# A change to a kernel

A Trainium2 kernel in raw Bass. Each change is traced through the code before it is run; then its result is given, and at the end why.

## The inputs

From the reference program:

~~~python
kernel_name = 'mk_conv_attn_hybrid_d4_conv_nchw256_r4_b38b8c'
~~~

The reference program's inputs, by name, type and shape:

~~~text
x: float32 [8, 64, 32, 32]
L0_conv_ln_g: float32 [12, 64]
L0_conv_ln_b: float32 [12, 64]
L0_conv_proj_w: float32 [12, 64, 64]
L0_conv_proj_b: float32 [12, 64]
L0_conv_convf_w: float32 [12, 64, 64]
L0_conv_convf_b: float32 [12, 64]
L0_conv_convb_w: float32 [12, 64, 64]
L0_conv_convb_b: float32 [12, 64]
L0_conv_dbc_w: float32 [12, 64, 64]
L0_conv_dtp_w: float32 [12, 64, 32]
L0_conv_dtp_b: float32 [12, 64]
L0_conv_A_log: float32 [12, 64, 16]
L0_conv_D_param: float32 [12, 64]
L1_conv_wq: float32 [16, 64, 3, 3]
L1_conv_bq: float32 [16]
L1_conv_wk: float32 [16, 64, 3, 3]
L1_conv_bk: float32 [16]
L1_conv_wv: float32 [64, 64, 3, 3]
L1_conv_bv: float32 [64]
L1_conv_fc1_w: float32 [4, 64]
L1_conv_fc1_b: float32 [4]
L1_conv_fc2_w: float32 [64, 4]
L1_conv_fc2_b: float32 [64]
L1_conv_fuse_w: float32 [64, 128, 1, 1]
L1_conv_fuse_b: float32 [64]
L2_attn_W: float32 [64, 64]
L2_ffn_W_gat: float32 [64, 16]
L2_ffn_att_src: float32 [4, 4]
L2_ffn_att_dst: float32 [4, 4]
L2_ffn_b_gat: float32 [16]
L2_ffn_ln_gamma: float32 [16]
L2_ffn_ln_beta: float32 [16]
L2_ffn_W1: float32 [4, 64, 128]
L2_ffn_b1: float32 [4, 128]
L2_ffn_W2: float32 [4, 128, 64]
L2_ffn_b2: float32 [4, 64]
L2_ffn_edge_index: int32 [2, 262144]
L3_attn_W0: float32 [64, 64]
L3_attn_b0: float32 [64]
L3_attn_Ws: float32 [64, 16]
L3_attn_bs: float32 [16]
L3_attn_Wqkv: float32 [64, 768]
L3_attn_bqkv: float32 [768]
L3_attn_Wout: float32 [256, 64]
L3_attn_bout: float32 [64]
L3_ffn_gate_w: float32 [64, 16]
L3_ffn_gate_b: float32 [16]
L3_ffn_w1: float32 [16, 64, 128]
L3_ffn_w2: float32 [16, 64, 128]
L3_ffn_w3: float32 [16, 128, 64]
~~~

## The kernel

This version passes the check below. Parts that the changes do not touch are left out, as marked.

~~~python
P = 128
B, C, H, W = 8, 64, 32, 32
L = H * W
PAIRS = B // 2
LAYERS = 12
NST = 16
RANK = 32
HALF = 512
TOK = B * L
TILES = TOK // P
PER = L // P
W_PROJ, W_CF, W_CB = 0, 128, 256
# ... lines 13 to 30 left out
    def after(self, name, turn=0):
# ... lines 32 to 34 left out
def ssm_stage(nc, x_in, params, consts, selectors, c_rows, x_sb):
# ... lines 36 to 49 left out
    with ExitStack() as ctx:
        def sb(name, shape, dt=fp32):
            return ctx.enter_context(nc.sbuf_tensor(name, shape, dt))
# ... lines 53 to 74 left out
        loaded, par_loaded, a_ready, carried = (sem(n) for n in ("loaded", "par_loaded", "a_ready", "carried"))
# ... lines 76 to 92 left out
        with nc.Block() as block:
# ... lines 94 to 458 left out
            def _(dve):
# ... lines 460 to 471 left out
                def gate(t):
# ... lines 473 to 491 left out
                with dve.Fori(0, TURNS - 1) as it:
                    for j in range(SHIFT, SHIFT + STEPS):
                        position(it, j, False)
                        if j == STEPS + 1:
                            gate(it)
                for j in range(SHIFT, STEPS):
                    position(TURNS - 1, j, True)
                gate(TURNS - 1)
# ... lines 500 to 508 left out
def conv_stage(nc, weights, consts, m_rows, x_sb, t_sb, search):
# ... lines 510 to 512 left out
    ALU, ACT, AX = mybir.AluOpType, mybir.ActivationFunctionType, mybir.AxisListType.X
# ... lines 514 to 516 left out
    ROWS = HALF // W
# ... lines 518 to 551 left out
    with ExitStack() as ctx:
        def sb(name, shape, dt=fp32):
            return ctx.enter_context(nc.sbuf_tensor(name, shape, dt))
# ... lines 555 to 570 left out
        E = [sb(f"E{k}", [P, L]) for k in range(4)]
# ... lines 572 to 579 left out
        loaded, zeroed = sem("loaded"), sem("zeroed")
# ... lines 581 to 592 left out
        with nc.Block() as block:
# ... lines 594 to 622 left out
            def _(pe):
# ... lines 624 to 659 left out
                def taps(q, group, tap):
# ... lines 661 to 666 left out
                    last = M(conv_ps[n % 2][:, :], cw[:, cols + tap * P:cols + (tap + 1) * P], window(tap, half * ROWS, ROWS),
# ... lines 668 to 887 left out
def norm_stage(nc, links, turn, t_sb, tn_sb, tag):
# ... lines 889 to 891 left out
    ALU, ACT, AX = mybir.AluOpType, mybir.ActivationFunctionType, mybir.AxisListType.X
# ... lines 893 to 926 left out
def graph_attn_stage(nc, w_strips, w_plain, consts, m_rows, tn_sb, t_sb, search):
# ... lines 928 to 930 left out
    ALU, ACT, AX = mybir.AluOpType, mybir.ActivationFunctionType, mybir.AxisListType.X
# ... lines 932 to 962 left out
    with ExitStack() as ctx:
        def sb(name, shape, dt=fp32):
            return ctx.enter_context(nc.sbuf_tensor(name, shape, dt))
# ... lines 966 to 977 left out
        E = [sb(f"g_E{k}", [P, 2, HALF]) for k in range(4)]
# ... lines 979 to 985 left out
        loaded, ones_set, folded = sem("g_loaded"), sem("g_ones"), sem("g_folded")
# ... lines 987 to 1187 left out
def project_stage(nc, links, call, weight, bias_rows, consts, tn_sb, tnT_sb, out_sb, tag):
# ... lines 1189 to 1192 left out
    E = out_sb.shape[2]
    TURNS, BANKS = TILES // (2 * GROUP), 4
    loaded, turned, kept, spread, projected, stored = links
# ... lines 1196 to 1260 left out
def top2_stage(nc, logits, tag):
# ... lines 1262 to 1264 left out
    ALU, ACT, AX = mybir.AluOpType, mybir.ActivationFunctionType, mybir.AxisListType.X
    E = logits.shape[2]
# ... lines 1267 to 1269 left out
        top, pos, g1, g2 = (ctx.enter_context(nc.sbuf_tensor(tag + n, [P, 2, TILES], fp32)) for n in ("_top", "_pos", "_g1", "_g2"))
# ... lines 1271 to 1320 left out
def expert_stage(nc, w_in, w_gate, w_out, consts, gate_rows, gates, tnT_sb, t_sb, tag):
# ... lines 1322 to 1325 left out
    E = gates.shape[2]
# ... lines 1327 to 1332 left out
    with ExitStack() as ctx:
        def sb(name, shape):
            return ctx.enter_context(nc.sbuf_tensor(tag + name, shape, fp32))
# ... lines 1336 to 1339 left out
        w1, wout = sb("_w1", [P, E, P]), sb("_wout", [P, E, C])
# ... lines 1341 to 1352 left out
        loaded, lifted, gates_turned, gates_kept, rows_stored = (
            sem(n) for n in ("_loaded", "_lifted", "_gates_turned", "_gates_kept", "_rows_stored"))
# ... lines 1355 to 1359 left out
        with nc.Block() as block:
            @block.sync
            def _(sp):
# ... lines 1363 to 1365 left out
                sp.dma_start(wout[:, :, :], w_out).then_inc(loaded, 16)
# ... lines 1367 to 1378 left out
            def _(pe):
# ... lines 1380 to 1387 left out
                def out_of(s, e, span):
# ... lines 1389 to 1391 left out
                    for a in range(2):
                        last = M(psO[span % 2][a * C:(a + 1) * C, :], wout[:, e, :], hid[s % 2][a][:, :],
# ... lines 1394 to 1479 left out
def slice_attn_stage(nc, weights, consts, tn_sb, t_sb):
# ... lines 1481 to 1484 left out
    ALU, ACT, AX = mybir.AluOpType, mybir.ActivationFunctionType, mybir.AxisListType.X
# ... lines 1486 to 1491 left out
        def sb(name, shape):
            return ctx.enter_context(nc.sbuf_tensor("s_" + name, shape, fp32))
# ... lines 1494 to 1517 left out
        loaded, ones_set = sem("loaded"), sem("ones")
# ... lines 1519 to 1699 left out
EDGES = 262144
FAN = 64
ECOLS = EDGES // P
# ... lines 1703 to 1709 left out
def sort_stage(nc, edges, consts, src_d, keep_d, pen_d, first_d, leaves_d, branches_d, roots_d, target0_d):
# ... lines 1711 to 1715 left out
    with ExitStack() as ctx:
        def sb(name, shape, dt=fp32):
            return ctx.enter_context(nc.sbuf_tensor("o_" + name, shape, dt))
# ... lines 1719 to 1721 left out
        es, ed = sb("es", [P, ECOLS], i32), sb("ed", [P, ECOLS], i32)
        f1, f2 = sb("f1", [P, ECOLS]), sb("f2", [P, ECOLS])
        key = [sb("key0", [P, ECOLS]), sb("key1", [P, ECOLS])]
        edge_col = sb("edge_col", [P, 2], i32)
        es2 = sb("es2", [P, ECOLS // FAN], i32)
        ps = ctx.enter_context(nc.psum_tensor("o_ps", [P, ECOLS], fp32))
        loaded, link, turned, copied, shifted, placed, stored = (
            sem(n) for n in ("loaded", "link", "turned", "copied", "shifted", "placed", "stored"))
        apart, last_of = sem("apart"), sem("last_of")
        BLOCKS = ECOLS // P
# ... lines 1732 to 1747 left out
        with nc.Block() as block:
            @block.sync
            def _(sp):
# ... lines 1751 to 1755 left out
                sp.dma_start(edge_col[1:P, 0:1], ed[0:P - 1, ECOLS - 1:ECOLS]).then_inc(placed, 16)
# ... lines 1757 to 1759 left out
                sp.dma_start(roots_d, ed[1:P:2, ECOLS - 1:ECOLS]).then_inc(stored, 16)
# ... lines 1761 to 1786 left out
            def _(dve):
# ... lines 1788 to 1805 left out
                for n, (kind, at) in enumerate(steps):
# ... lines 1807 to 1812 left out
                    elif kind == "flip" and at == COL_BITS:
                        half = ECOLS // 2
# ... lines 1815 to 1837 left out
                V.tensor_copy(es2[:, :], ed[:, FAN - 1:ECOLS:FAN]).then_inc(last_of, 1)
                dve.wait_ge(placed, 16)
                after(V.tensor_tensor(f1[:, 1:ECOLS], ed[:, 1:ECOLS], ed[:, 0:ECOLS - 1], ALU.is_equal))
# ... lines 1841 to 1845 left out
def graph_tables(nc):
# ... lines 1847 to 1851 left out
    return {
        "src": dram("src", (P, ECOLS), i32), "keep": dram("keep", (P, ECOLS), fp32), "pen": dram("pen", (P, ECOLS), fp32),
        "first": dram("first", (P, ECOLS), fp32), "target0": dram("target0", (P, 1), i32),
# ... lines 1855 to 1864 left out
GATES = 4
HEADS_G = 4
HE = HEADS_G * GATES
ROW_T = HE + HEADS_G
ROW_O = 2 * HEADS_G + HE
CHUNK = 32
CHUNKS = ECOLS // CHUNK
GOTS = 4
class EndSearch:
    def __init__(self, nc, ctx, found, tables):
# ... lines 1875 to 1877 left out
        def sb(name, shape, dt=fp32):
            return ctx.enter_context(nc.sbuf_tensor("s_" + name, shape, dt))
# ... lines 1880 to 1885 left out
        self.count, self.base, self.end, self.begin = (sb(n, [P, TILES]) for n in ("count", "base", "end", "begin"))
        self.end_i, self.begin_i = sb("end_i", [P, TILES], i32), sb("begin_i", [P, TILES], i32)
        self.empty, self.row, self.col = (sb(n, [P, TILES]) for n in ("empty", "row", "col"))
        self.zero = sb("zero", [P, ECOLS])
# ... lines 1890 to 1917 left out
    def _count(self, dve, keys):
        from concourse import mybir
        V, ALU = self.nc.vector, mybir.AluOpType
        self._link(dve, V.tensor_tensor(self.under[:, :, :], keys,
                                        self.node[:, :].unsqueeze(2).broadcast_to([P, TILES, FAN]), ALU.is_le))
        self._link(dve, V.reduce_sum(self.count[:, :], self.under[:, :, :], mybir.AxisListType.X))
    def _descend(self, dve):
        from concourse import mybir
        V, ALU = self.nc.vector, mybir.AluOpType
        self._link(dve, V.tensor_scalar(self.count[:, :], self.count[:, :], float(FAN - 1), None, ALU.min))
    def first_level(self, dve):
        V = self.nc.vector
# ... lines 1930 to 1937 left out
        V, ALU = self.nc.vector, mybir.AluOpType
# ... lines 1939 to 1946 left out
        V, ALU = self.nc.vector, mybir.AluOpType
# ... lines 1948 to 1965 left out
        self._link(dve, V.tensor_tensor(self.col[:, :], self.col[:, :], self.row[:, :], ALU.is_ge))
        self._link(dve, V.tensor_tensor(self.empty[:, :], self.empty[:, :], self.row[:, :], ALU.add))
        self._link(dve, V.scalar_tensor_tensor(self.carry_idx[:, :], self.col[:, :], 2.0 * OUTSIDE, self.empty[:, :],
                                               ALU.mult, ALU.add))
    def shift(self, sp):
        sp.wait_ge(self.shifted, 1)
        sp.dma_start(self.begin[1:P, :], self.end[0:P - 1, :]).then_inc(self.shifted, 16)
        sp.dma_start(self.begin[0:1, 1:TILES], self.end[P - 1:P, 0:TILES - 1]).then_inc(self.shifted, 16)
def graph_stage(nc, att_rows, feat, tables, experts, tnT_sb, y_all, x, found):
    import concourse.bass as bass
    from concourse import mybir
    from contextlib import ExitStack
    fp32, i32 = mybir.dt.float32, mybir.dt.int32
    ALU, ACT, AX = mybir.AluOpType, mybir.ActivationFunctionType, mybir.AxisListType.X
    Off = bass.IndirectOffsetOnAxis
    node_tbl, target_tbl, place_tbl, edge_tbl, carry_tbl = (
        tables[n] for n in ("node", "target", "place", "edge", "carry"))
    scores = x["scores"]
    def whole(t):
        return t[tuple([slice(None)] * len(t.shape))]
    with ExitStack() as outer:
        def keep_sb(name, shape, dt=fp32):
            return outer.enter_context(nc.sbuf_tensor("r_" + name, shape, dt))
        row = keep_sb("row", [P, TILES, ROW_T])
        adst = keep_sb("adst", [P, TILES, HEADS_G])
        att = keep_sb("att", [P, 5 * HE])
        end_idx, start_idx, carry_idx, places_filled = found
        state = keep_sb("state", [P, ROW_O])
        ad0 = keep_sb("ad0", [P, HEADS_G])
        with ExitStack() as ctx:
            def sb(name, shape, dt=fp32):
                return ctx.enter_context(nc.sbuf_tensor("n_" + name, shape, dt))
            def sem(name):
                return ctx.enter_context(nc.semaphore("n_" + name))
            prod = sb("prod", [P, TILES, HE])
            t0 = sb("t0", [P, 1], i32)
            loaded, zeroed, link, rows_out, spread = (
                sem(n) for n in ("loaded", "zeroed", "link", "rows_out", "spread"))
            with nc.Block() as block:
                NODE_ROWS = 5
                @block.sync
                def _(sp):
                    sp.dma_start(whole(att), att_rows).then_inc(loaded, 16)
                    sp.dma_start(t0[:, :], x["target0"]).then_inc(loaded, 16)
                    sp.wait_ge(link, NODE_ROWS)
                    sp.dma_start(node_tbl.rearrange("(i p) f -> p i f", p=P), whole(row)).then_inc(rows_out, 16)
                    sp.dma_start(target_tbl.rearrange("(i p) f -> p i f", p=P), whole(adst)).then_inc(rows_out, 16)
                @block.gpsimd
                def _(pool):
                    nc.gpsimd.memset(ad0[:, :], 0.0).then_inc(zeroed, 1)
                    pool.wait_ge(zeroed, 1)
                    pool.wait_ge(loaded, 32)
                    pool.wait_ge(rows_out, 32)
                    nc.gpsimd.indirect_dma_start(out=ad0[:, :], out_offset=None, in_=target_tbl,
                                                 in_offset=Off(ap=t0[:, 0:1], axis=0),
                                                 bounds_check=NODES - 1, oob_is_err=False).then_inc(spread, 16)
                    pool.wait_ge(places_filled, 64)
                    for i in range(TILES):
                        nc.gpsimd.indirect_dma_start(out=place_tbl, out_offset=Off(ap=start_idx[:, i:i + 1], axis=0),
                                                     in_=adst[:, i, :], in_offset=None,
                                                     bounds_check=EDGES - 1, oob_is_err=False).then_inc(spread, 16)
                    pool.wait_ge(spread, 16 * (TILES + 1))
                @block.vector
                def _(dve):
                    V = nc.vector
                    count = [0]
                    def link_(ins):
                        ins.then_inc(link, 1)
                        count[0] += 1
                        dve.wait_ge(link, count[0])
                    dve.wait_ge(loaded, 32)
                    def att_sum(out, at):
                        link_(V.tensor_tensor(whole(prod), whole(feat), att[:, at * HE:(at + 1) * HE].unsqueeze(1).broadcast_to([P, TILES, HE]), ALU.mult))
                        link_(V.tensor_reduce(out, prod[:, :, :].rearrange("p i (h e) -> p i h e", h=HEADS_G), AX, ALU.add))
                    att_sum(adst[:, :, :], 1)
                    att_sum(row[:, :, HE:ROW_T], 0)
                    link_(V.tensor_copy(row[:, :, 0:HE], whole(feat)))
                    assert count[0] == NODE_ROWS
        with ExitStack() as ctx:
            def sb(name, shape, dt=fp32):
                return ctx.enter_context(nc.sbuf_tensor("g2_" + name, shape, dt))
            def sem(name):
                return ctx.enter_context(nc.semaphore("g2_" + name))
            keep, pen = sb("keep", [P, ECOLS]), sb("pen", [P, ECOLS])
            tgt = sb("tgt", [P, ECOLS, HEADS_G])
            gate, spare = sb("gate", [P, GOTS + 1]), sb("spare", [P, 4])
            idx = [sb(f"idx{k}", [P, CHUNK], i32) for k in range(GOTS)]
            got = [sb(f"got{k}", [P, CHUNK, ROW_T]) for k in range(GOTS)]
            out = [sb(f"out{k}", [P, CHUNK, ROW_O]) for k in range(2)]
            e = sb("e", [P, HEADS_G, CHUNK + 1])
            banks = [ctx.enter_context(nc.psum_tensor(f"g2_{n}", [P, HALF], fp32)) for n in ("penx", "m", "w_ps")]
# ... lines 2057 to 2063 stand in the diff
            gathered, idx_here = ([sem(f"{n}{k}") for k in range(GOTS)] for n in ("gathered", "idx_here"))
            consumed, exps, written = sem("consumed"), sem("exps"), [sem("written0"), sem("written1")]
            pen_ready, copied_out, targets_ready, kept = sem("pen_ready"), sem("copied_out"), sem("targets_ready"), sem("kept")
            DVE_STEPS = Steps("e leaky m w r0 r1 mkeep msg sums")
            edge_v = edge_tbl.rearrange("(p c) f -> p (c f)", p=P)
            def columns(a):
                return a.rearrange("p a c -> p (a c)")
            assert CHUNKS == GATES * (TILES // GROUP)
            win, wout = sb("win", [C, GATES, P]), sb("wout", [P, GATES, C])
            b1, b2 = sb("b1", [P, GATES]), sb("b2", [P, GATES, C])
            tokens, hid = sb("tokens", [C, HALF]), sb("hid", [P, HALF])
            ps_h = ctx.enter_context(nc.psum_tensor("g2_ps_h", [P, HALF], fp32))
            ps_y = ctx.enter_context(nc.psum_tensor("g2_ps_y", [P, HALF], fp32))
            w_loaded, tok_ready, h_ready, hid_ready, y_ready, y_kept = (
                sem(n) for n in ("w_loaded", "tok_ready", "h_ready", "hid_ready", "y_ready", "y_kept"))
            with nc.Block() as block:
                @block.sync
                def _(sp):
                    for dst, given in zip((win, wout, b1, b2), experts):
                        sp.dma_start(whole(dst), given).then_inc(w_loaded, 16)
                    for k in range(GOTS):
                        sp.dma_start(idx[k][:, :], x["src"][:, k * CHUNK:(k + 1) * CHUNK]).then_inc(idx_here[k], 16)
                    sp.dma_start(keep[:, :], x["keep"]).then_inc(loaded, 16)
                    sp.dma_start(pen[:, :], x["pen"]).then_inc(loaded, 16)
                    sp.dma_start(whole(tgt), place_tbl.rearrange("(p c) h -> p c h", p=P)).then_inc(loaded, 16)
                    for k in range(2):
                        sp.dma_start(spare[:, 2 * k:2 * k + 2], x["first"][:, 0:2]).then_inc(written[k], 16)
                    with sp.Fori(0, CHUNKS // 2) as pair:
                        for k in range(2):
                            c = pair * 2 + k
                            sp.wait_ge(copied_out, c * 2 + 4)
                            sp.dma_start(edge_v[:, bass.ds(c * (CHUNK * ROW_O), CHUNK * ROW_O)],
                                         out[k][:, :, :].rearrange("p c f -> p (c f)")).then_inc(written[k], 16)
                    for k in range(2):
                        sp.wait_ge(written[k], 16 * (CHUNKS // 2) + 16)
                    for k in range(GOTS):
                        sp.wait_ge(idx_here[k], 16 * (CHUNKS // GOTS) + 16)
                @block.gpsimd
                def _(pool):
                    nc.gpsimd.memset(gate[:, :], 0.0).then_inc(opened, 1)
                    with pool.Fori(0, CHUNKS // GOTS) as lap:
                        for k in range(GOTS):
                            pool.wait_ge(opened, lap * GOTS + k + 1)
                            pool.wait_ge(idx_here[k], lap * 16 + 16)
                            nc.gpsimd.tensor_tensor(gate[:, k:k + 1], gate[:, GOTS:GOTS + 1], gate[:, GOTS:GOTS + 1], ALU.add).then_inc(opened, 1)
                            for j in range(CHUNK):
                                nc.gpsimd.indirect_dma_start(out=got[k][:, j, :], out_offset=None, in_=node_tbl,
                                                             in_offset=Off(ap=idx[k][:, j:j + 1], axis=0)).then_inc(gathered[k], 16)
                @block.tensor
                def _(pe):
                    pe.wait_ge(w_loaded, 64)
                    with pe.Fori(0, CHUNKS // GATES) as turn:
                        for ex in range(GATES):
                            c = turn * GATES + ex
                            if ex == 0:
                                pe.wait_ge(tok_ready, turn + 1)
                            pe.wait_ge(hid_ready, c + 1)
                            nc.tensor.matmul(ps_h[:, :], win[:, ex, :], tokens[:, :], start=True, stop=True).then_inc(h_ready, 1)
                            pe.wait_ge(hid_ready, c + 2)
                            pe.wait_ge(y_kept, c + 1)
                            for g in range(GROUP):
                                last = nc.tensor.matmul(ps_y[:, g * C:(g + 1) * C], hid[:, g * P:(g + 1) * P], wout[:, ex, :],
                                                        start=True, stop=True)
                            last.then_inc(y_ready, 1)
                @block.scalar
                def _(act):
                    act.wait_ge(w_loaded, 64)
                    A = nc.scalar.activation
                    def spread_penalty(cols):
                        A(penx[:, :, 1:CHUNK + 1], pen[:, cols].unsqueeze(1).broadcast_to([P, HEADS_G, CHUNK]),
                          ACT.Copy).then_inc(pen_ready, 1)
                    A(hid[:, 0:1], b1[:, 0:1], ACT.Copy).then_inc(hid_ready, 1)
                    act.wait_ge(loaded, 48)
                    act.wait_ge(y_kept, 1)
                    spread_penalty(slice(0, CHUNK))
                    with act.Fori(0, CHUNKS // GATES) as turn:
                        for ex in range(GATES):
                            c, k, g, pair = turn * GATES + ex, ex % 2, ex % GOTS, turn * (GATES // 2) + ex // 2
                            if ex == 0:
                                act.wait_ge(y_kept, c + 1)
                                A(tokens[:, :], tnT_sb[:, bass.ds(turn * HALF, HALF)], ACT.Copy).then_inc(tok_ready, 1)
                            act.wait_ge(link, DVE_STEPS.after("r1", c))
                            A(w_ps[:, :, 0:CHUNK], w[:, :, :], ACT.Exp).then_inc(exps, 1)
                            A(X[:, 0:HEADS_G, 1:CHUNK + 1], w[:, :, :], ACT.Exp).then_inc(exps, 1)
                            A(R[:, 0:HEADS_G, 1:CHUNK + 1], r[:, :, :], ACT.Exp).then_inc(exps, 1)
                            A(R[:, HEADS_G:ROWS, 1:CHUNK + 1].rearrange("p (h e) c -> p h e c", h=HEADS_G),
                              r[:, :, :].unsqueeze(2).broadcast_to([P, HEADS_G, GATES, CHUNK]), ACT.Exp).then_inc(exps, 1)
                            spread_penalty(bass.ds(((c + 1) % CHUNKS) * CHUNK, CHUNK))
                            act.wait_ge(link, DVE_STEPS.after("sums", c))
                            act.wait_ge(written[k], pair * 16 + 16)
                            A(out[k][:, :, 0:HEADS_G].rearrange("p c h -> p h c"), m[:, :, 1:CHUNK + 1], ACT.Copy).then_inc(copied_out, 1)
                            A(out[k][:, :, HEADS_G:ROW_O].rearrange("p c f -> p f c"), O[:, :, 1:CHUNK + 1],
                              ACT.Copy).then_inc(copied_out, 1)
                            act.wait_ge(consumed, c + GOTS + 1)
                            nc.scalar.dma_start(idx[g][:, :], x["src"][:, bass.ds(((c + GOTS) % CHUNKS) * CHUNK, CHUNK)]
                                                ).then_inc(idx_here[g], 16)
                            act.wait_ge(y_kept, c + 1)
                            act.wait_ge(h_ready, c + 1)
                            A(hid[:, :], ps_h[:, :], ACT.Gelu, bias=b1[:, ex:ex + 1]).then_inc(hid_ready, 1)
                @block.vector
                def _(dve):
                    V = nc.vector
                    dve.wait_ge(loaded, 48)
                    V.memset(e[:, :, 0:1], -BIG).then_inc(kept, 1)
                    V.memset(X[:, :, 0:1], 0.0).then_inc(consumed, GOTS)
                    V.memset(R[:, :, 0:1], 0.0).then_inc(link, 1)
                    V.memset(penx[:, :, 0:1], -GUARD).then_inc(copied_out, 2)
                    for h in range(HEADS_G):
                        row_t = tgt[:, :, h:h + 1].rearrange("p c o -> p (c o)")
                        V.tensor_tensor_scan(row_t, keep[:, :], row_t, ad0[:, h:h + 1], ALU.mult, ALU.add).then_inc(targets_ready, 1)
                    dve.wait_ge(kept, 1)
                    dve.wait_ge(copied_out, 2)
                    dve.wait_ge(targets_ready, HEADS_G)
                    dve.wait_ge(link, 1)
                    dve.wait_ge(consumed, GOTS)
                    dve.wait_ge(w_loaded, 64)
                    V.memset(state[:, 0:1], 0.0).then_inc(y_kept, 1)
                    dve.wait_ge(y_kept, 1)
                    with dve.Fori(0, CHUNKS // GATES) as turn:
                        for ex in range(GATES):
                            c, g = turn * GATES + ex, ex % GOTS
                            cols = bass.ds(c * CHUNK, CHUNK)
                            def own(name):
                                dve.wait_ge(link, DVE_STEPS.after(name, c))
                            dve.wait_ge(gathered[g], turn * (16 * CHUNK) + 16 * CHUNK)
                            V.tensor_tensor(e[:, :, 1:CHUNK + 1], tgt[:, cols, :].rearrange("p c h -> p h c"),
                                            got[g][:, :, HE:ROW_T].rearrange("p c h -> p h c"), ALU.add).then_inc(link, 1)
                            own("e")
                            V.scalar_tensor_tensor(e[:, :, 1:CHUNK + 1], e[:, :, 1:CHUNK + 1], 0.2, e[:, :, 1:CHUNK + 1],
                                                   ALU.mult, ALU.max).then_inc(link, 1)
                            own("leaky")
                            dve.wait_ge(pen_ready, c + 1)
                            dve.wait_ge(copied_out, c * 2 + 2)
                            V.tensor_tensor_scan(columns(m[:, :, :]), columns(penx[:, :, :]), columns(e[:, :, :]),
                                                 -BIG, ALU.add, ALU.max).then_inc(link, 1)
                            own("m")
                            V.tensor_tensor(w[:, :, :], e[:, :, 1:CHUNK + 1], m[:, :, 1:CHUNK + 1], ALU.subtract).then_inc(link, 1)
                            V.tensor_tensor(r[:, :, :], pen[:, cols].unsqueeze(1).broadcast_to([P, HEADS_G, CHUNK]),
                                            m[:, :, 1:CHUNK + 1], ALU.subtract).then_inc(link, 1)
                            own("r0")
                            V.tensor_tensor(r[:, :, :], r[:, :, :], m[:, :, 0:CHUNK], ALU.add).then_inc(link, 1)
                            V.tensor_copy(e[:, :, 0:1], m[:, :, CHUNK:CHUNK + 1]).then_inc(link, 1)
                            dve.wait_ge(exps, c * 4 + 1)
                            V.tensor_tensor(X[:, HEADS_G:ROWS, 1:CHUNK + 1].rearrange("p (h e) c -> p h e c", h=HEADS_G),
                                            got[g][:, :, 0:HE].rearrange("p c (h e) -> p h e c", h=HEADS_G),
                                            w_ps[:, :, 0:CHUNK].unsqueeze(2).broadcast_to([P, HEADS_G, GATES, CHUNK]),
                                            ALU.mult).then_inc(link, 1)
                            own("msg")
                            dve.wait_ge(exps, c * 4 + 4)
                            V.tensor_tensor_scan(columns(O[:, :, :]), columns(R[:, :, :]), columns(X[:, :, :]),
                                                 0.0, ALU.mult, ALU.add).then_inc(link, 1)
                            own("sums")
                            V.tensor_copy(X[:, :, 0:1], O[:, :, CHUNK:CHUNK + 1]).then_inc(consumed, 1)
                            dve.wait_ge(consumed, c + GOTS + 1)
                            dve.wait_ge(y_ready, c + 1)
                            V.tensor_tensor(y_all[:, bass.ds(turn * GROUP, GROUP), ex * C:(ex + 1) * C],
                                            ps_y[:, 0:GROUP * C].rearrange("p (g c) -> p g c", g=GROUP),
                                            b2[:, ex, :].unsqueeze(1).broadcast_to([P, GROUP, C]), ALU.add).then_inc(y_kept, 1)
                    V.tensor_copy(state[:, 0:HEADS_G], e[:, :, 0]).then_inc(kept, 1)
                    V.tensor_copy(state[:, HEADS_G:ROW_O], X[:, :, 0]).then_inc(kept, 1)
                    dve.wait_ge(kept, 3)
        with ExitStack() as ctx:
            def sb(name, shape, dt=fp32):
                return ctx.enter_context(nc.sbuf_tensor("k_" + name, shape, dt))
            def sem(name):
                return ctx.enter_context(nc.semaphore("k_" + name))
            con = sb("con", [P, K_COLS])
            whole_run = sb("whole_run", [P, 2])
            wide = sb("wide", [P, 4, HE])
            line, prev = sb("line", [HE, 4, P]), sb("prev", [HE, P])
            grow, wt = sb("grow", [HE, P]), sb("wt", [HE, P])
            shifted = sb("shifted", [HE, 3, P])
            back = sb("back", [P, ROW_O])
            ps = ctx.enter_context(nc.psum_tensor("k_ps", [P, HALF], fp32))
            ps2 = ctx.enter_context(nc.psum_tensor("k_ps2", [P, HALF], fp32))
            loaded, link, pe_done, exp_done, out_done = sem("loaded"), sem("link"), sem("pe"), sem("exp"), sem("out")
            exp_in = sem("exp_in")
            with nc.Block() as block:
                WIDE, EXPS, SHIFTED, LAST = 4, 11, 18, 21
                @block.sync
                def _(sp):
                    sp.dma_start(con[:, :], x["consts"]).then_inc(loaded, 16)
                    sp.dma_start(whole_run[:, :], x["first"][:, ECOLS - 2:ECOLS]).then_inc(loaded, 16)
                    sp.wait_ge(link, LAST)
                    sp.dma_start(carry_tbl, back[:, :]).then_inc(out_done, 16)
                    sp.wait_ge(out_done, 16)
                @block.tensor
                def _(pe):
                    pe.wait_ge(loaded, 32)
                    pe.wait_ge(link, WIDE)
                    for q in range(4):
                        last = nc.tensor.transpose(ps[0:HE, q * P:(q + 1) * P], wide[:, q, :], con[:, K_ID:K_ID + P])
                    last.then_inc(pe_done, 1)
                    pe.wait_ge(link, SHIFTED)
                    for q in range(3):
                        last = nc.tensor.transpose(ps2[:, q * HE:(q + 1) * HE], shifted[:, q, :], con[0:HE, K_ID:K_ID + HE])
# ... lines 2260 to 2266 left out
                def _(dve):
# ... lines 2268 to 2273 left out
                    def spread(a):
                        return a.unsqueeze(2).broadcast_to([P, HEADS_G, GATES])
# ... lines 2276 to 2278 left out
                    link_(V.tensor_copy(wide[:, 0, :], whole_run[:, 1:2].broadcast_to([P, HE])))
# ... lines 2280 to 2284 left out
                    link_(V.tensor_copy(line[:, :, :], ps[0:HE, :].rearrange("p (q c) -> p q c", q=4)))
# ... lines 2286 to 2304 left out
                    def head(q):
                        return ps2[:, q * HE:(q + 1) * HE].rearrange("p (h e) -> p h e", h=HEADS_G)[:, :, 0]
                    link_(V.tensor_copy(back[:, 0:HEADS_G], head(0)))
                    link_(V.tensor_copy(back[:, HEADS_G:2 * HEADS_G], head(1)))
                    link_(V.tensor_copy(back[:, 2 * HEADS_G:ROW_O], ps2[:, 2 * HE:3 * HE]))
                    assert count[0] == LAST
        with ExitStack() as ctx:
            def sb(name, shape, dt=fp32):
                return ctx.enter_context(nc.sbuf_tensor("j_" + name, shape, dt))
# ... lines 2314 to 2316 left out
            H4, H16 = [P, TILES, HEADS_G], [P, TILES, HE]
# ... lines 2318 to 2324 left out
            with nc.Block() as block:
# ... lines 2326 to 2342 left out
                def _(act):
# ... lines 2344 to 2347 left out
                    nc.scalar.activation(rstd[:, :], rstd[:, :], ACT.Ln, bias=eps[:, :], scale=1.0 / HE).then_inc(exps, 1)
# ... lines 2349 to 2351 left out
                def _(dve):
# ... lines 2353 to 2359 left out
                    def spread(a):
                        return a.unsqueeze(3).broadcast_to([P, TILES, HEADS_G, GATES])
                    def heads(a):
                        return a.rearrange("p i (h e) -> p i h e", h=HEADS_G)
                    def vec(at):
                        return att[:, at * HE:(at + 1) * HE].unsqueeze(1).broadcast_to(H16)
                    NM, NS, NF = slice(0, HEADS_G), slice(HEADS_G, 2 * HEADS_G), slice(2 * HEADS_G, ROW_O)
                    dve.wait_ge(set_, 5)
                    link_(TT(whole(es), row[:, :, HE:ROW_T], whole(adst), ALU.add))
# ... lines 2369 to 2385 left out
                    link_(TT(heads(whole(tmp)), heads(row[:, :, 0:HE]), spread(wts[:, 2, :, :]), ALU.mult))
# ... lines 2387 to 2390 left out
                    link_(V.tensor_scalar(mean[:, :], mean[:, :], 1.0 / HE, None, ALU.mult))
# ... lines 2392 to 2401 left out
def gated_sum_stage(nc, gates, y_all, t_sb):
    from concourse import mybir
    fp32, ALU = mybir.dt.float32, mybir.AluOpType
    with nc.sbuf_tensor("gs_sum", [P, TILES, C], fp32) as total, nc.semaphore("gs_link") as link, nc.Block() as block:
        @block.vector
        def _(dve):
            V = nc.vector
            y = y_all[:, :, :].rearrange("p i (e c) -> p i e c", e=GATES)
            V.tensor_tensor(y, y, gates[:, :, :].unsqueeze(3).broadcast_to([P, TILES, GATES, C]), ALU.mult).then_inc(link, 1)
            dve.wait_ge(link, 1)
            V.tensor_reduce(total[:, :, :], y_all[:, :, :].rearrange("p i (e c) -> p i c e", e=GATES),
                            mybir.AxisListType.X, ALU.add).then_inc(link, 1)
# ... lines 2414 to 2502 left out
    out[C, SW_QKV:SW_QKV + 3 * HD3] = inp["L3_attn_bqkv"]
    out[:, SW_OUT:SW_OUT + 2 * C] = inp["L3_attn_Wout"].reshape(2, P, C).transpose(1, 0, 2).reshape(P, 2 * C)
    out[:C, SV_B0] = inp["L3_attn_b0"]
    out[:, SR_B0:SR_B0 + C] = inp["L3_attn_b0"][None]
    out[:, SR_BS:SR_BS + SLICES] = inp["L3_attn_bs"][None]
    out[:, SR_BO:SR_BO + C] = inp["L3_attn_bout"][None]
    return out
def _graph_vectors(inp):
    import numpy as np
    row = np.concatenate([inp["L2_ffn_" + n].reshape(-1) for n in ("att_src", "att_dst", "b_gat", "ln_gamma", "ln_beta")])
    return np.ascontiguousarray(np.broadcast_to(row[None], (P, row.size)))
def build(nc, a, out):
    from concourse import mybir
    from contextlib import ExitStack
    fp32 = mybir.dt.float32
    con = a["consts"]
    tables = graph_tables(nc)
    sort_stage(nc, a["edges"], con, *[tables[n] for n in ("src", "keep", "pen", "first")], tables["leaves"].rearrange("(p c) f -> p (c f)", p=P),
               *[tables[n] for n in ("branch_rows", "roots_col", "target0")])
    i32 = mybir.dt.int32
    with (nc.sbuf_tensor("end_idx", [P, TILES], i32) as end_idx, nc.sbuf_tensor("start_idx", [P, TILES], i32) as start_idx,
          nc.sbuf_tensor("carry_idx", [P, TILES], i32) as carry_idx, nc.semaphore("places_filled") as places_filled,
          nc.semaphore("norm_act") as norm_act, nc.semaphore("norm_dve") as norm_dve,
          nc.sbuf_tensor("t_sb", [P, TILES, C], fp32) as t_sb, ExitStack() as link_ctx):
        found = (end_idx, start_idx, carry_idx, places_filled)
        norm_links = (norm_act, norm_dve)
        project_links = tuple(link_ctx.enter_context(nc.semaphore("project_" + n))
                              for n in ("loaded", "turned", "kept", "spread", "projected", "stored"))
        with nc.sbuf_tensor("x_sb", [P, PAIRS, L], fp32) as x_sb, ExitStack() as search_ctx:
            ssm_stage(nc, a["x"], a["ssm"], con, a["selectors"], tables["c_rows"], x_sb)
            search = EndSearch(nc, search_ctx, found, tables)
            conv_stage(nc, a["conv"], con, tables["m_rows"], x_sb, t_sb, search)
            with nc.sbuf_tensor("tn_a", [P, TILES, C], fp32) as tn_sb:
                norm_stage(nc, norm_links, 0, t_sb, tn_sb, "n1")
                graph_attn_stage(nc, a["attn_padded"], a["attn"], con, tables["m_rows"], tn_sb, t_sb, search)
        with (nc.sbuf_tensor("tnT_a", [C, TOK], fp32) as tnT_sb,
              nc.sbuf_tensor("gates_a", [P, TILES, GATES], fp32) as gates,
              nc.sbuf_tensor("feat", [P, TILES, HE], fp32) as feat):
            with nc.sbuf_tensor("tn_b", [P, TILES, C], fp32) as tn_sb:
                norm_stage(nc, norm_links, 1, t_sb, tn_sb, "n2")
                project_stage(nc, project_links, 0, a["gat"], a["gat_bias"], con, tn_sb, tnT_sb, feat, "pa")
            with nc.sbuf_tensor("y_all", [P, TILES, GATES * C], fp32) as y_all:
                graph_stage(nc, a["gat_vectors"], feat, tables, [a["moe2_" + n] for n in ("in", "out", "b1", "b2")],
                            tnT_sb, y_all, dict(tables, scores=gates, consts=con), found)
                top2_stage(nc, gates, "ta")
                gated_sum_stage(nc, gates, y_all, t_sb)
        with nc.sbuf_tensor("tn_c", [P, TILES, C], fp32) as tn_sb:
            norm_stage(nc, norm_links, 2, t_sb, tn_sb, "n3")
            slice_attn_stage(nc, a["slice"], con, tn_sb, t_sb)
            norm_stage(nc, norm_links, 3, t_sb, tn_sb, "n4")
            with (nc.sbuf_tensor("tnT_b", [C, TOK], fp32) as tnT_sb,
                  nc.sbuf_tensor("gates_b", [P, TILES, EXPERTS], fp32) as gates):
                project_stage(nc, project_links, 1, a["gate_w"], a["gate_b"], con, tn_sb, tnT_sb, gates, "pb")
                top2_stage(nc, gates, "tb")
                expert_stage(nc, a["moe3_in"], a["moe3_gate"], a["moe3_out"], con, tables["gate_rows"], gates, tnT_sb, t_sb, "eb")
        with nc.semaphore("written_out") as written_out, nc.Block() as block:
            @block.sync
            def _(sp):
                sp.dma_start(out, t_sb[:, :, :]).then_inc(written_out, 16)
                sp.wait_ge(written_out, 16)
def kernel(**inputs):
    import numpy as np
    import concourse.bacc as bacc
    from concourse import mybir
    from concourse.bass_utils import run_bass_kernel_spmd
    inp = {k: np.asarray(v) for k, v in inputs.items()}
    flat = np.ascontiguousarray
    def rows(v):
        return flat(np.broadcast_to(v[None], (P,) + v.shape))
    arrays = {
        "x": flat(inp["x"].reshape(PAIRS, P, L).transpose(1, 0, 2)),
        "edges": flat(inp["L2_ffn_edge_index"].reshape(2, P, ECOLS)),
        "consts": _constants(), "selectors": _selectors(),
        "ssm": _ssm_parameters(inp), "conv": _conv_weights(inp),
        "attn_padded": _padded_heads(inp["L2_attn_W"]), "attn": flat(inp["L2_attn_W"]),
        "gat": flat(inp["L2_ffn_W_gat"]), "gat_bias": np.zeros((P, HE), np.float32), "gat_vectors": _graph_vectors(inp),
        "moe2_in": flat(inp["L2_ffn_W1"].transpose(1, 0, 2)), "moe2_out": flat(inp["L2_ffn_W2"].transpose(1, 0, 2)),
        "moe2_b1": flat(inp["L2_ffn_b1"].T), "moe2_b2": rows(inp["L2_ffn_b2"]),
        "slice": _slice_weights(inp),
        "gate_w": flat(inp["L3_ffn_gate_w"]), "gate_b": rows(inp["L3_ffn_gate_b"]),
# ... lines 2583 to 2589 stand in the diff
    build(nc, aps, out)
    result = run_bass_kernel_spmd(nc, [{"in_" + n: a for n, a in arrays.items()}], core_ids=[0])
    tokens = result.results[0]["out"].transpose(1, 0, 2).reshape(B, L, C)
    return flat(tokens.transpose(0, 2, 1)).reshape(B, C, H, W)
~~~

## The check

Each version is built for the chip and then run in the instruction-level simulator with its race detector on. The run must end, and the outputs must be finite and agree with the reference within bounds. A version can fail by a data race, a semaphore race, a deadlock, NaN or inf, wrong values, a read of memory that it has not written, or a refusal by the build. The simulator fills memory that was never written with NaN and refuses most reads of bytes that still belong to an earlier tile.

## Change 1, to the kernel above

~~~diff
--- before.py
+++ after.py
@@ -2057,7 +2057,8 @@
             penx, m, w_ps = (b[:, 0:HEADS_G * (CHUNK + 1)].rearrange("p (h c) -> p h c", h=HEADS_G) for b in banks)
             w, r = sb("w", [P, HEADS_G, CHUNK]), sb("r", [P, HEADS_G, CHUNK])
             ROWS = HEADS_G + HE
-            X, O = (sb(n, [P, ROWS, CHUNK + 1]) for n in ("X", "O"))
+            X = feat[:, :, :].rearrange("p i f -> p (i f)")[:, 0:ROWS * (CHUNK + 1)].rearrange("p (f c) -> p f c", f=ROWS)
+            O = sb("O", [P, ROWS, CHUNK + 1])
             two_banks = ctx.enter_context(nc.psum_tensor("g2_R", [P, L], fp32))
             R = two_banks[:, 0:ROWS * (CHUNK + 1)].rearrange("p (f c) -> p f c", f=ROWS)
             loaded, opened, link = sem("loaded"), sem("opened"), sem("link")
@@ -2583,7 +2584,7 @@
         "moe3_in": flat(inp["L3_ffn_w1"].transpose(1, 0, 2)), "moe3_gate": flat(inp["L3_ffn_w2"].transpose(1, 0, 2)),
         "moe3_out": flat(inp["L3_ffn_w3"].transpose(1, 0, 2)),
     }
-    nc = bacc.Bacc("TRN2", target_bir_lowering=False, num_devices=1)
+    nc = bacc.Bacc("TRN2", target_bir_lowering=False, num_devices=1, dynamic_dma_scratch_size=32768)
     aps = {n: nc.dram_tensor("in_" + n, a.shape, mybir.dt.from_np(a.dtype), kind="ExternalInput").ap()
            for n, a in arrays.items()}
     out = nc.dram_tensor("out", (P, TILES, C), mybir.dt.float32, kind="ExternalOutput").ap()
~~~

### Trace

1. The diff by hunk.
- Hunk 1: `X` is no longer its own tensor `g2_X`. It becomes a view of `feat`, flattened, columns 0 to `ROWS * (CHUNK + 1)`, shaped `[P, ROWS, CHUNK + 1]`. `O` keeps its tensor. No semaphore or PSUM bank is touched.
- Hunk 2: `dynamic_dma_scratch_size=32768` is added to `Bacc`, which concerns the SBUF reserve for DMA descriptors.

2. Does the view fit? HE = 16, ROWS = 20, 20 × 33 = 660 elements. TILES = 8192 / 128 = 64, so a `feat` row has 64 × 16 = 1024 fp32 elements. 660 < 1024, the merge is contiguous, and dim 0 remains the partition. The last element, `X[:, 19, 32]`, is element 659. It is an fp32 SBUF operand starting at partition 0, legal for ScalarE and VectorE as used.

3. Is `feat` still needed when `X` overwrites it? `project_stage(... feat, "pa")` writes it. The `n_` block reads it in both `att_sum` calls and in `link_(V.tensor_copy(row[:, :, 0:HE], whole(feat)))`. `link_` makes VectorE wait for `link` = 5 after that copy, so the first VectorE write, `V.memset(X[:, :, 0:1], 0.0)`, follows a completed read. ScalarE's first write, `A(X[:, 0:HEADS_G, 1:CHUNK + 1], ...)`, stands behind `act.wait_ge(y_kept, 1)` and `DVE_STEPS.after("r1", 0)`, both raised by later VectorE instructions. The final block takes the features from `row[:, :, 0:HE]`. Most of its other lines are left out, and no printed line reads `feat` again.

4. Is every byte of `X` written before it is read? At c = 0 the memset writes column 0, and `dve.wait_ge(consumed, GOTS)` covers it. ScalarE writes rows 0 to 3, columns 1 to 32, with the second `exps` increment. "msg" writes rows 4 to 19. The scan waits on `own("msg")` and `exps` ≥ 4, so all 660 elements are fresh. At c = 31 the wait is `exps` ≥ 128 and at c = 63 it is 256. ScalarE's write for c + 1 waits on "r1" of c + 1, which VectorE issues after `wait_ge(consumed, c + GOTS + 1)`, so it follows the scan and the column 0 copy. The alias adds no race here.

5. Does SBUF still hold the kernel? The Trainium skill, page "SBUF — State Buffer", gives 224 KiB active per partition, less 16 KiB of descriptor scratch. It also notes that 192 KiB is the trn1 figure and not the limit. Taking the argument as bytes per partition, the reserve becomes 32768 and the space is 229376 − 32768 = 196608 bytes. A tensor with fewer partitions still reserves its bytes on all 128.

6. The live total in the `g2_` block, in bytes per partition. GROUP = 4, from `CHUNKS == GATES * (TILES // GROUP)` with CHUNKS = 2048 / 32 = 64.
- From `build`: three index tensors 768, `t_sb` 16384, `tnT_a` 32768, `gates_a` 1024, `feat` 4096, `y_all` 65536. Sum 120576.
- `r_` tensors: `row` 5120, `adst` 1024, `att` 320, `state` 96, `ad0` 16. Sum 6576.
- `keep` and `pen` 16384, `tgt` 32768, `gate` and `spare` 36, `idx` 512, `got` 10240, `out` 6144, `e` 528, `w` and `r` 1024, `O` 2640. Sum 70276.
- `win` 2048, `wout` 1024, `b1` 16, `b2` 1024, `tokens` 2048, `hid` 2048. Sum 8208.
- Total 205636. With the old `X` it was 208276, under the old space of 212992, which agrees with the passing version.

7. The comparison. 205636 − 196608 = 9028 bytes too many, before any alignment padding. The alias frees only 2640 bytes while the reserve takes 16384 more. Running sum: 127152 + 70276 = 197428 already exceeds 196608, so an allocation inside the `g2_` block, around `O`, runs out of space. The `n_` tensors are freed by then and `tn_b` closed earlier, so neither is counted.

8. Could the argument mean something else? The Trainium skill does not say what unit the argument has. 32768 is twice the 16 KiB per partition that it lists, which fits the reading of step 5. Earlier stages have most of their allocations left out, so their totals cannot be formed. An overflow there would be the same kind of failure, only sooner.

9. Weighing. The alias of `X` on `feat` closes on `link_` after the copy into `row` and on the waits of step 4. The space sum does not close, and allocation happens while the kernel is built, ahead of any simulated instruction. The build should refuse the kernel for lack of SBUF space, in the edge block of `graph_stage` at the latest.

Verdict before the run: the build refuses it (chance of passing: 10 in 100).

### Result

The version was refused by the build.

~~~text
AssertionError: ran out of SBUF while allocating tensor g2_O (dt.float32[128, 20, 33]); need 2640B, have 1600B (base=227744, top=229344)
  line 2591, in kernel: build(nc, aps, out)
  line 2546, in build: graph_stage(nc, a["gat_vectors"], feat, tables, [a["moe2_" + n] for n in ("in", "out", "b1", "b2")],
  line 2061, in graph_stage: O = sb("O", [P, ROWS, CHUNK + 1])
  line 2046, in sb: return ctx.enter_context(nc.sbuf_tensor("g2_" + name, shape, dt))
~~~

## Trying a fix

Step 7 predicted this overflow in the edge block. The message's `g2_O` needs 2640 bytes at base 227744, leaving 1600 below top 229344. `dynamic_dma_scratch_size=32768` set it off: with `win` to `hid` and 32-byte padding still to come, about 9280 bytes are missing.

~~~diff
--- before.py
+++ after.py
@@ -2047,5 +2047,6 @@
             def sem(name):
                 return ctx.enter_context(nc.semaphore("g2_" + name))
-            keep, pen = sb("keep", [P, ECOLS]), sb("pen", [P, ECOLS])
+            keep = y_all[:, :, :].rearrange("p i f -> p (i f)")[:, 0:ECOLS]
+            pen = sb("pen", [P, ECOLS])
             tgt = sb("tgt", [P, ECOLS, HEADS_G])
             gate, spare = sb("gate", [P, GOTS + 1]), sb("spare", [P, 4])
@@ -2053,8 +2054,9 @@
             got = [sb(f"got{k}", [P, CHUNK, ROW_T]) for k in range(GOTS)]
             out = [sb(f"out{k}", [P, CHUNK, ROW_O]) for k in range(2)]
-            e = sb("e", [P, HEADS_G, CHUNK + 1])
+            e = scores[:, :, :].rearrange("p i f -> p (i f)")[:, 0:HEADS_G * (CHUNK + 1)].rearrange("p (h c) -> p h c", h=HEADS_G)
             banks = [ctx.enter_context(nc.psum_tensor(f"g2_{n}", [P, HALF], fp32)) for n in ("penx", "m", "w_ps")]
             penx, m, w_ps = (b[:, 0:HEADS_G * (CHUNK + 1)].rearrange("p (h c) -> p h c", h=HEADS_G) for b in banks)
-            w, r = sb("w", [P, HEADS_G, CHUNK]), sb("r", [P, HEADS_G, CHUNK])
+            w, r = (feat[:, :, :].rearrange("p i f -> p (i f)")[:, at:at + HEADS_G * CHUNK].rearrange("p (h c) -> p h c", h=HEADS_G)
+                    for at in (TILES * HE - 2 * HEADS_G * CHUNK, TILES * HE - HEADS_G * CHUNK))
             ROWS = HEADS_G + HE
             X = feat[:, :, :].rearrange("p i f -> p (i f)")[:, 0:ROWS * (CHUNK + 1)].rearrange("p (f c) -> p f c", f=ROWS)
~~~

Both halves of the change stay. `keep` lies in `y_all`, first overwritten after the scans; `w` and `r` take `feat` elements 768 to 1023, past `X`; `e` takes `scores`, unused until after this block. That frees 8192 + 1024 + 544 = 9760 bytes, leaving about 480. The later left-out stages, whose totals under the larger reserve cannot be formed, are the remaining risk; they likely fit, since `y_all` is freed before the slice and expert stages. Chance of passing: 80 in 100.

The patched version passed the check.

The run confirms that the kernel now builds with the larger reserve and with `X` on `feat`; it was not run on a chip. The patch cures the space fault: it adds no wait and gives up only the separate storage of `keep`, `e`, `w` and `r`. Moving `e` to `scores` rests on left-out lines that fill it later. The forecast's "they likely fit" was a guess that the run bore out. No run tested a hunk alone.

## Why change 1 failed

Rule: at every moment the live SBUF tensors and the descriptor reserve together must fit in a partition's active bytes. It comes from the build's message and from the 224 KiB that the Trainium skill gives on its page "SBUF — State Buffer". Before the change, the smaller reserve protected these lines: the same allocations plus a separate `X` fitted beside it.

On a chip. The build refuses this version, so no program exists and nothing reaches a chip.

The trace in hindsight. Steps 6 and 7 decided it. Their sums recount correctly, and step 7 places the overflow around the refused tensor.

Step 5 is slightly off: "the space is 229376 − 32768 = 196608". With the message's top, 32 bytes lower, it is at most 196576, so step 7's unpadded excess "9028" is at least 9060. If the top was the same before the change, step 6's old space "212992" was at least 32 bytes too large.

Steps 5 and 8 guessed that the argument means bytes per partition, and the message's base fits that within 188 bytes, likely padding and small reserves. The message also settles step 8's doubt: no earlier stage overflowed.

Step 3 rested on left-out lines of the final block. The patched version keeps `X` on `feat`, which supports steps 2 to 4 in the simulator.

To carry over. When a change enlarges `dynamic_dma_scratch_size` or the live tensors, add up the per-partition bytes live in each nest of `sbuf_tensor` scopes, padding included, and compare the largest sum with 224 KiB less the reserve. Leave a little room for bytes that the build holds back, such as the 32 at the top here. An alias made in the same change helps only by the bytes of the tensor it removes.
